# Key-side angle matmuls split into two 64-row tiles with a matching feature column order, and column-tiled turn subtraction in every unit

A Trainium2 kernel in raw Bass, reviewed for correctness before it was run.

## The reference

~~~python
import numpy as np
import jax
import jax.numpy as jnp
def _softmax(x, axis=-1):
    return jax.nn.softmax(x, axis=axis)
def _gelu(x):
    return jax.nn.gelu(x, approximate=True)
def _silu(x):
    return jax.nn.silu(x)
def _sigmoid(x):
    return jax.nn.sigmoid(x)
def _layernorm(x, axis=-1, eps=1e-05):
    m = jnp.mean(x, axis=axis, keepdims=True)
    v = jnp.var(x, axis=axis, keepdims=True)
    return (x - m) / jnp.sqrt(v + eps)
def _scatter_add(tgt, idx, src, axis=0):
    return tgt.at[idx].add(src)
def _segment_sum(src, seg, n):
    return jax.ops.segment_sum(src, seg, n)
kernel_name = 'mk_seq_postln_d1_jaxref_r8_811099'
def setup_inputs(seed: int=0):
    np.random.seed(seed)
    _w = jnp.asarray
    def _L0_attn_setup():
        import jax, jax.numpy as jnp
        import numpy as np
        import math
        D_MODEL = 128
        N_HEAD = 16
        D_HEAD = D_MODEL // N_HEAD
        D_KMAP = 128
        B, L = (4, 512)
        def _fourier_kernel(x, proj_mat):
            p = jnp.einsum('blhd,dm->blhm', x, proj_mat) / math.sqrt(D_HEAD)
            return jnp.concatenate([jnp.cos(p), jnp.sin(p)], axis=-1) / math.sqrt(D_KMAP)
        key = jax.random.key(seed)
        ks = jax.random.split(key, 10)
        s = 1.0 / math.sqrt(D_MODEL)
        inp = {'x': jax.random.normal(ks[0], (B, L, D_MODEL), dtype=jnp.float32), 'proj_mat': jax.random.normal(ks[1], (D_HEAD, D_KMAP), dtype=jnp.float32), 'Wq': jax.random.uniform(ks[2], (D_MODEL, D_MODEL), minval=-s, maxval=s), 'bq': jax.random.uniform(ks[3], (D_MODEL,), minval=-s, maxval=s), 'Wk': jax.random.uniform(ks[4], (D_MODEL, D_MODEL), minval=-s, maxval=s), 'bk': jax.random.uniform(ks[5], (D_MODEL,), minval=-s, maxval=s), 'Wv': jax.random.uniform(ks[6], (D_MODEL, D_MODEL), minval=-s, maxval=s), 'bv': jax.random.uniform(ks[7], (D_MODEL,), minval=-s, maxval=s), 'Wo': jax.random.uniform(ks[8], (D_MODEL, D_MODEL), minval=-s, maxval=s), 'bo': jax.random.uniform(ks[9], (D_MODEL,), minval=-s, maxval=s)}
        return inp
    _L0_attn_in = _L0_attn_setup()
    def _L0_ffn_setup():
        import jax, jax.numpy as jnp
        import numpy as np
        B, S, D = (4, 256, 128)
        EXP = 4
        H = EXP * D
        E = 8
        TOP_K = 2
        key = jax.random.key(seed)
        ks = jax.random.split(key, 8)
        scale1 = 1.0 / np.sqrt(D)
        scale2 = 1.0 / np.sqrt(H)
        x = jax.random.normal(ks[0], (B, S, D), dtype=jnp.float32)
        W1 = jax.random.uniform(ks[1], (E, D, H), jnp.float32, -scale1, scale1)
        b1 = jax.random.uniform(ks[2], (E, H), jnp.float32, -scale1, scale1)
        W2 = jax.random.uniform(ks[3], (E, H, D), jnp.float32, -scale2, scale2)
        b2 = jax.random.uniform(ks[4], (E, D), jnp.float32, -scale2, scale2)
        Wr = jax.random.uniform(ks[5], (D, E), jnp.float32, -scale1, scale1)
        br = jax.random.uniform(ks[6], (E,), jnp.float32, -scale1, scale1)
        return {'input_emb': x, 'W1': W1, 'b1': b1, 'W2': W2, 'b2': b2, 'Wr': Wr, 'br': br}
    _L0_ffn_in = _L0_ffn_setup()
    _d = {'L0_attn_x': _L0_attn_in['x'], 'L0_attn_proj_mat': _L0_attn_in['proj_mat'], 'L0_attn_Wq': _L0_attn_in['Wq'], 'L0_attn_bq': _L0_attn_in['bq'], 'L0_attn_Wk': _L0_attn_in['Wk'], 'L0_attn_bk': _L0_attn_in['bk'], 'L0_attn_Wv': _L0_attn_in['Wv'], 'L0_attn_bv': _L0_attn_in['bv'], 'L0_attn_Wo': _L0_attn_in['Wo'], 'L0_attn_bo': _L0_attn_in['bo'], 'L0_ffn_W1': _L0_ffn_in['W1'], 'L0_ffn_b1': _L0_ffn_in['b1'], 'L0_ffn_W2': _L0_ffn_in['W2'], 'L0_ffn_b2': _L0_ffn_in['b2'], 'L0_ffn_Wr': _L0_ffn_in['Wr'], 'L0_ffn_br': _L0_ffn_in['br']}
    _x0 = _d['L0_attn_x']
    _d['L0_attn_x'] = jax.random.normal(jax.random.fold_in(jax.random.key(seed), 1), (8, 512, 128), dtype=_x0.dtype)
    del _x0
    return _d
def reference(L0_attn_x, L0_attn_proj_mat, L0_attn_Wq, L0_attn_bq, L0_attn_Wk, L0_attn_bk, L0_attn_Wv, L0_attn_bv, L0_attn_Wo, L0_attn_bo, L0_ffn_W1, L0_ffn_b1, L0_ffn_W2, L0_ffn_b2, L0_ffn_Wr, L0_ffn_br):
    def _L0_attn_ref(x, proj_mat, Wq, bq, Wk, bk, Wv, bv, Wo, bo):
        import jax, jax.numpy as jnp
        import numpy as np
        import math
        D_MODEL = 128
        N_HEAD = 16
        D_HEAD = D_MODEL // N_HEAD
        D_KMAP = 128
        B, L = (4, 512)
        def _fourier_kernel(x, proj_mat):
            p = jnp.einsum('blhd,dm->blhm', x, proj_mat) / math.sqrt(D_HEAD)
            return jnp.concatenate([jnp.cos(p), jnp.sin(p)], axis=-1) / math.sqrt(D_KMAP)
        Bv, Lv, _ = x.shape
        q = (x @ Wq.T + bq).reshape(Bv, Lv, N_HEAD, D_HEAD)
        k = (x @ Wk.T + bk).reshape(Bv, Lv, N_HEAD, D_HEAD)
        v = (x @ Wv.T + bv).reshape(Bv, Lv, N_HEAD, D_HEAD)
        q_prime = _fourier_kernel(q, proj_mat)
        k_prime = _fourier_kernel(k, proj_mat)
        kv = jnp.einsum('blhm,blhd->bhmd', k_prime, v)
        out = jnp.einsum('blhm,bhmd->blhd', q_prime, kv)
        out = out.reshape(Bv, Lv, D_MODEL)
        return out @ Wo.T + bo
    def _L0_ffn_ref(input_emb, W1, b1, W2, b2, Wr, br):
        import jax, jax.numpy as jnp
        import numpy as np
        B, S, D = (4, 256, 128)
        EXP = 4
        H = EXP * D
        E = 8
        TOP_K = 2
        logits = jnp.einsum('bsd,de->bse', input_emb, Wr) + br
        route_w = jax.nn.softmax(logits, axis=-1)
        _, topk_idx = jax.lax.top_k(route_w, TOP_K)
        mask = jax.nn.one_hot(topk_idx, E, dtype=route_w.dtype).sum(-2)
        routed = route_w * mask
        routed = routed / routed.sum(axis=-1, keepdims=True)
        h = jax.nn.relu(jnp.einsum('bsd,edh->ebsh', input_emb, W1) + b1[:, None, None, :])
        expert_out = jnp.einsum('ebsh,ehd->ebsd', h, W2) + b2[:, None, None, :]
        return jnp.einsum('bse,ebsd->bsd', routed, expert_out)
    x = L0_attn_x
    x = _layernorm(x + _L0_attn_ref(x, L0_attn_proj_mat, L0_attn_Wq, L0_attn_bq, L0_attn_Wk, L0_attn_bk, L0_attn_Wv, L0_attn_bv, L0_attn_Wo, L0_attn_bo), axis=-1)
    x = _layernorm(x + _L0_ffn_ref(x, L0_ffn_W1, L0_ffn_b1, L0_ffn_W2, L0_ffn_b2, L0_ffn_Wr, L0_ffn_br), axis=-1)
    return x
_drawn_inputs = setup_inputs
def setup_inputs(seed=0):
    import zlib
    import numpy as np
    out = dict(_drawn_inputs(seed))
    spreads = {}
    factors = {'L0_attn_bq': 3.339,
     'L0_attn_bk': 2.935,
     'L0_attn_bo': 7.401,
     'L0_ffn_b1': 3.505,
     'L0_ffn_b2': 3.053}
    for name, (base, spread) in spreads.items():
        noise = np.random.default_rng([zlib.crc32(name.encode()), seed]).standard_normal(out[name].shape)
        drawn = base * np.exp(spread * noise) if base else spread * noise
        out[name] = jnp.asarray(drawn.astype(out[name].dtype))
    for name, factor in factors.items():
        out[name] = (out[name] * factor).astype(out[name].dtype)
    return out
~~~

## The kernel before

This version passed the check below.

Parts that the change does not touch are left out, as marked.

~~~python
import math
from contextlib import ExitStack
import concourse.bass as bass
from concourse import mybir
F32 = mybir.dt.float32
U32 = mybir.dt.uint32
BF16 = mybir.dt.bfloat16
F32R = mybir.dt.float32r
F16 = mybir.dt.float16
ALU = mybir.AluOpType
ACT = mybir.ActivationFunctionType
AX = mybir.AxisListType
P = 128
BATCH, LEN = 8, 512
LT = LEN // P
TILES = BATCH * LT
HEADS, DH = 16, 8
HG = 4
G = HEADS // HG
PADH = P // G
FEAT = 128
PARTS = 2
SPL = PARTS * PARTS
BO_PARTS = 3
PADW = PADH + DH
STK = SPL * G * DH
EXP, HID, HT = 8, 512, 4
UC = 1024
UNITS = 2 * HG * G * LEN // UC
HALF = UNITS // 2
RING = 3
KV_STEP = [4, 5, 6, 7, 8, 9, 10, 11]
KV_LAST = [5, 5, 6, 7, 8, 9, 10, 11]
N_WLOADS = 12
N_SETUP = 5
BO_STEPS = 10
POOL_SQ = (1, 3, 8, 12)
ACT_SQ = (7, 9, 11, 14)
TURN = 1.0 / (2.0 * math.pi * math.sqrt(DH))
MAGIC = 12582912.0
TWO_PI = 6.2831850051879883
EPS = 1e-5
KV_SCALE = 1.0 / FEAT
MAGIC_LAST = 0.5 - 1.0 / 256
TOPK = 2
ROWS = BATCH * LEN
REGION = ROWS + P
XW = P + 3
N_TILES = 72
RUN = 71
UNROLL = 8
RING_X = UNROLL
QUAD = UNROLL // 2
AHEAD = 2
SEND_LAG = 3
AT_W1, AT_B2, AT_B1 = HID, 2 * HID, 2 * HID + P
WROW = AT_B1 + HT
W_RING = 4
NOW = WROW - AT_W1
EARLY_TILES = 40
EARLY_BATCHES = 6
BIAS_E = EXP // 2
ADDS_ON_DVE = (0, 1, 2, 3, 5, 15, 16, 24, 25, 26, 27, 28, 29, 30, 31, 32)
SENDS_AT = 24
READS_AT = 4
SUMS_ON_PE = (4, 6, 7)
LAST_CUT = 3
def slot(phase, u):
    return (UNITS * phase + u) % RING
DVE_SQ = tuple(u for u in range(UNITS) if u not in POOL_SQ + ACT_SQ)
def before(u, whose):
    return sum(x in whose for x in range(u))
def build(nc, x, proj, Wq, bq, Wk, bk, Wv, bv, Wo, bo, W1, b1, W2, b2, Wr, br,
          c_ident, c_negi, c_mask, c_iota, c_base, c_tile, c_tri, c_tok, c_pad, out):
    parts_dram = nc.dram_tensor("parts_dram", [BATCH, 2, HEADS, PARTS, PARTS, DH, LEN], F32).ap()
    routed_dram = nc.dram_tensor("routed_dram", [(EXP + 1) * REGION, XW], F32).ap()
    expert_dram = nc.dram_tensor("expert_dram", [TOPK * ROWS + N_TILES * P, P], F32).ap()
    x_rows = x.rearrange("b (p t) d -> b p t d", t=LT)
    out_rows = out.rearrange("b (p t) d -> b p t d", t=LT)
    ctx = ExitStack()
    with ctx:
        def sb(name, shape, dt=F32):
            return ctx.enter_context(nc.sbuf_tensor(name, shape, dt))
        def sem(name):
            return ctx.enter_context(nc.semaphore(name))
        ident = sb("ident", [P, P])
        negi = sb("negi", [P, P], F16)
        mask = sb("mask", [P, G])
        is_part = sb("is_part", [P, PARTS])
        w_raw = sb("w_raw", [P, 4, P])
        wo_perm = sb("wo_perm", [P, P])
        wT = sb("wT", [P, 3, P])
        woT = sb("woT", [P, P])
        bqk = sb("bqk", [2, P])
        bqk_t = sb("bqk_t", [P, 2])
        bv_raw = sb("bv_raw", [P, P])
        bv_bc = sb("bv_bc", [P, LT, P])
        bo_bc = sb("bo_bc", [P, P])
        pr = sb("pr", [STK, FEAT])
        pr_high = sb("pr_high", [STK, FEAT], F32R)
        pr_part = sb("pr_part", [STK, FEAT])
        proj_stk = sb("proj_stk", [STK, G, FEAT], F32R)
        wr_s = sb("wr_s", [P, EXP])
        br_bc = sb("br_bc", [P, EXP])
        iota = sb("iota", [P, EXP])
        base = sb("base", [P, EXP])
        base_0 = sb("base_0", [P, EXP])
        tile_no = sb("tile_no", [P, N_TILES])
        tri = sb("tri", [P, P], F16)
        ones_b = sb("ones_b", [P, P], F16)
        part_32 = sb("part_32", [P, 1])
        pad_rows = sb("pad_rows", [P, XW])
        rows_s = sb("rows_s", [P, LT, XW])
        ends_u = sb("ends_u", [P, EXP], U32)
        xr_T = sb("xr_T", [P, LEN])
        lg = sb("lg", [P, LT, EXP])
# ... lines 117 to 136 left out
        parts = sb("parts", [P, 2, PARTS, LEN], F32R)
        stk = sb("stk", [STK, 2, HG, LEN], F32R)
        experts = sb("experts", [P, EXP, WROW])
        sel = sb("sel", [P, PARTS, STK], F32R)
        v_pad = sb("v_pad", [P, LT, G, HG * PADW])
        turns = sb("turns", [P, 2, UC], F16)
        feats = sb("feats", [P, HALF, 2, UC])
        kvT = sb("kvT", [P, 2, FEAT])
        x_sum = sb("x_sum", [P, 2, 2])
        bv_col = sb("bv_col", [P, 1])
# ... lines 147 to 158 left out
        def take(n):
            free_at[0] += n
            return fflat[:, free_at[0] - n:free_at[0]]
        fflat_early = HALF // 2 * 2 * UC
        w_now = take(W_RING * NOW).rearrange("p (r n) -> p r n", r=W_RING)
        xg = take(RING_X * XW).rearrange("p (r n) -> p r n", r=RING_X)
# ... lines 165 to 177 left out
        def cut(n):
            table_at[0] += n
            return tflat[:, table_at[0] - n:table_at[0]]
        ended = cut(EARLY_TILES * EXP).rearrange("p (i e) -> p i e", i=EARLY_TILES)
        tiles_f = cut(8 * EXP).rearrange("p (k e) -> p k e", k=8)
# ... lines 183 to 193 left out
        ang = ctx.enter_context(nc.psum_tensor("ang", [P, 3, UC], F32))
        misc = ctx.enter_context(nc.psum_tensor("misc", [P, 2, 512], F32))
# ... lines 196 to 221 left out
        def wait(eng, name, per, b, off):
            sm = s[name] if isinstance(name, str) else name
            if isinstance(b, int):
                if per * b + off > 0:
                    eng.wait_ge(sm, per * b + off)
            else:
                eng.wait_ge(sm, b * per + off)
        def hold(eng, name, per, b, off):
# ... lines 230 to 232 left out
        def added(eng, n):
            on_dve = sum(t in ADDS_ON_DVE for t in range(n + 1))
            if n in ADDS_ON_DVE:
                eng.wait_ge(s["xb_v"], on_dve)
            else:
                eng.wait_ge(s["xb_p"], n + 1 - on_dve)
        def back(i, r, n):
            return (i, r - n) if r >= n else (i - 1, r - n + UNROLL)
        def dense(pads):
            return pads.rearrange("p n (a w) -> p n a w", a=HG)[:, :, :, 0:DH]
        tile8 = [P, LT, EXP]
        def sum_parts(n):
            return (slice(0, LAST_CUT), slice(LAST_CUT, LT)) if n == BATCH - 1 else (slice(0, LT),)
        def sum_at(n, part):
            bank = banks[SUMS_ON_PE.index(n) + (part.start > 0)]
            return bank[:, part.start * P:part.stop * P]
        def summed_rows(n, t):
            if n not in SUMS_ON_PE:
                return y_back[:, n, 0, t, :]
            bank = banks[SUMS_ON_PE.index(n) + (n == BATCH - 1 and t >= LAST_CUT)]
            return bank[:, t * P:(t + 1) * P]
        def over(v, shape):
            return v.broadcast_to(shape)
        def tile_steps(steps):
            for n in range(RUN + SEND_LAG):
                steps(n, *divmod(n, UNROLL))
        def entries(engine, table, i, most):
            cols = table[0:1, i * UNROLL:(i + 1) * UNROLL] if isinstance(i, int) \
                else table[0:1, bass.ds(i * UNROLL, UNROLL)]
            return nc.values_load_multi_w_load_instructions(cols, engines=[engine], min_val=0, max_val=most)[1]
        def entry(engine, n):
            return nc.values_load_multi_w_load_instructions(tab_e[0:1, n:n + 1], engines=[engine], min_val=0,
                                                            max_val=EXP - 1)[1][0]
        def expert(x_e):
            return experts[:, bass.ds(x_e, 1), :].rearrange("p a n -> p (a n)")
        def sequences(body):
            for b in range(BATCH):
# ... lines 270 to 274 left out
        def x_of(b):
            return x_all[:, b * LT:(b + 1) * LT, :]
        @block.sync
        def _(sp):
            sp.dma_start(w_raw[:, 0, :], Wk).then_inc(s["k_in"], 16)
            sp.dma_start(w_raw[:, 1, :], Wq).then_inc(s["qv_in"], 16)
            sp.dma_start(pr[:, :], proj.unsqueeze(0).broadcast_to([G * SPL, DH, FEAT])).then_inc(s["proj_in"], 16)
            sp.dma_start(w_raw[:, 2, :], Wv).then_inc(s["qv_in"], 16)
            for dst, src in (
# ... lines 284 to 287 left out
            def write(b, side):
# ... lines 289 to 293 left out
                hold(sp, "parts_out", 32 * SPL, b, 16 * SPL * (side + 1))
            def read(b, side, hg):
                hold(sp, "angles", UNITS, b, HALF * side + 2 * hg + 2 - UNITS)
                rows = parts_dram[b, side].rearrange("(a g) j i d n -> a (g j i d) n", a=HG)
                sp.dma_start(stk[:, side, hg, :].bitcast(F32), rows[hg]).then_inc(stk_in[side][hg], 16)
            def at_unit(b, u):
                hold(sp, "angles", UNITS, b, u + 1)
            def load_x(b):
                sp.dma_start(x_of(b), x_rows[b]).then_inc(x_rows_in[b], 16)
            load_x(1)
            for side in range(2):
                write(0, side)
                for hg in range(HG):
                    if side or hg:
                        read(0, side, hg)
            for b in range(2, BATCH):
                load_x(b)
# ... lines 311 to 328 left out
            def second_side(b):
                for hg in range(HG):
                    at_unit(b, READS_AT + hg)
                    read(b, 1, hg)
                    if hg and b < BATCH - 1:
                        load_expert(3 * (b - 1) + hg - 1)
            def next_batch(b):
                write(b, 0)
                read(b, 0, 0)
                read(b, 0, 1)
                write(b, 1)
                for hg in range(2, HG):
                    at_unit(b - 1, 10 + hg)
                    read(b, 0, hg)
            for b in range(1, BATCH):
                if b > 1:
# ... lines 345 to 348 left out
            sp.wait_ge(s["tab_ok"], 2)
            rows = entries(mybir.EngineType.SP, tab_row, 0, (EXP + 1) * REGION - P)
            sp.wait_ge(s["scattered"], 16 * TOPK * LT * EARLY_BATCHES)
            sp.wait_ge(s["out_mm"], HG * (BATCH - 1) + HG // 2)
# ... lines 353 to 358 left out
            for r in range(UNROLL):
                load_tile(0, r, rows[r])
            for i in range(1, N_TILES // UNROLL):
                if i == EARLY_TILES // UNROLL:
# ... lines 363 to 369 left out
                    sp.wait_ge(s["pads_in"], 16 * (EXP + 1))
                rows = entries(mybir.EngineType.SP, tab_row, i, (EXP + 1) * REGION - P)
                for r in range(UNROLL):
                    load_tile(i, r, rows[r])
            for r in range(UNROLL):
                sp.wait_ge(y_sem[r], 16 * ((RUN - r + UNROLL - 1) // UNROLL))
# ... lines 376 to 386 left out
        def _(pe):
# ... lines 388 to 398 left out
            def project(side, bank, b, *free):
                wait(pe, "xT_ev", 1, b, 1)
                wait(pe, *free)
                pe.matmul(misc[:, bank, :], wT[:, side, :], xT[:, :], start=True, stop=True)\
                    .then_inc(s["kq"[side] + "_mm"], 1)
            def v_product(b, bank, *free):
                wait(pe, *free)
                for t in range(LT):
                    mm = pe.matmul(misc[:, bank, t * P:(t + 1) * P], xT[:, t * P:(t + 1) * P], wT[:, 2, :],
                                   start=True, stop=True)
                mm.then_inc(s["v_mm"], 1)
            x_T(0)
            pe.wait_ge(s["qv_in"], 32)
            for i in (1, 2):
                mm = pe.transpose(raw_bank[1][:, (i - 1) * P:i * P], w_raw[:, i, :], ident[:, :])
            mm.then_inc(s["raw_T"], 1)
            project(0, 1, 0, "raw_ev", 0, 0, 1)
            project(1, 0, 0, "raw_ev", 0, 0, 2)
            pe.wait_ge(s["negi_in"], 16)
            def wo_turn():
                pe.wait_ge(s["pad_ok"], 1)
                pe.wait_ge(s["xT_ev"], 2)
                pe.transpose(misc[:, 0, 0:P], wo_perm[:, :], ident[:, :])
                pe.wait_ge(s["b1_in"], 16)
                pe.transpose(misc[:, 0, P:P + EXP * HT], b1_raw[:, :], ident[0:EXP * HT, 0:EXP * HT])\
                    .then_inc(s["raw_T"], 1)
            def first_heads(i):
                if i == 0:
                    pe.wait_ge(s["sel_ok"], 1)
                    pe.wait_ge(s["raw_ev"], 2)
                    pe.wait_ge(s["k_ev"], 1)
                else:
                    pe.wait_ge(s["split"], 1)
                mm = pe.matmul(sel_out, sel[:, i, :], parts[:, 0, i, :], start=(i == 0), stop=(i == PARTS - 1))
                if i == PARTS - 1:
                    mm.then_inc(s["sel_mm"], 1)
            def angles(b, ph, u):
                side, hg, half = u // HALF, u % HALF // 2, u % 2
                if b == 0 and u < 2:
                    pe.wait_ge(s["sel_ev"], u + 1)
                elif u == 0:
                    wait(pe, stk_in[0][0], 16, b, 0)
                elif half == 0:
                    wait(pe, stk_in[side][hg], 16, b, 16)
                wait(pe, "sines", UNITS, b, u - RING + 1)
                a = ang[:, slot(ph, u), :]
                if side == 0:
                    for t in range(2):
                        tok = (2 * half + t) * P
                        mm = pe.matmul(a[:, t * 512:(t + 1) * 512], stk[:, 0, hg, tok:tok + P],
                                       proj_stk[:, :, :].rearrange("p g m -> p (g m)"),
                                       start=True, stop=False, skip_group_check=True)
                else:
                    for t in range(2):
                        g = 2 * half + t
                        rows = slice(g * PADH, (g + 1) * PADH)
                        mm = pe.matmul(a[:, t * 512:(t + 1) * 512], proj_stk[rows, g, :], stk[rows, 1, hg, :],
                                       start=True, stop=False, skip_group_check=True)
                mm.then_inc(s["angles"], 1)
            def reduce_turns(b, ph, u):
                wait(pe, "rounded", UNITS, b, u + 1)
                tiles = [slice(32 * i, 32 * i + 32) for i in range(G)] if HALF <= u < UNITS - 1 else [slice(0, P)]
                for t in range(2):
                    for cols in tiles:
                        mm = pe.matmul(ang[cols, slot(ph, u), t * 512:(t + 1) * 512], negi[:, cols],
                                       turns[:, u % 2, t * 512:(t + 1) * 512], start=False, stop=True,
                                       skip_group_check=True)
                mm.then_inc(s["reduced"], 1)
            def squared(b, u):
                wait(pe, "sq_v", len(DVE_SQ), b, before(u + 1, DVE_SQ))
                wait(pe, "sq_p", len(POOL_SQ), b, before(u + 1, POOL_SQ))
                wait(pe, "sq_a", len(ACT_SQ), b, before(u + 1, ACT_SQ))
            def kv_product(b, u, *free):
                hg, half = u // 2, u % 2
                squared(b, u)
                if u == 0:
                    wait(pe, "v_ev", 1, b, 1)
                    wait(pe, *free)
                for t in range(2):
                    for g in range(G):
                        at = (t * G + g) * FEAT
                        mm = pe.matmul(misc[32 * g:32 * g + 32, 0, 0:2 * FEAT].rearrange("p (a m) -> p a m", a=2),
                                       v_pad[:, 2 * half + t, g, hg * PADH:(hg + 1) * PADH],
                                       feats[:, u, :, at:at + FEAT],
                                       start=(u == 0 and t == 0), stop=(u == HALF - 1 and t == 1),
                                       skip_group_check=True)
                mm.then_inc(s["kvT_mm"], 1)
            def v_total(b, *free):
                wait(pe, *free)
                pe.matmul(misc[:, 1, P:P + 2], wT[:, 2, :], x_sum[:, b % 2, :], start=True, stop=True,
                          skip_group_check=True).then_inc(s["v_sum_mm"], 1)
            def kv_turn(b):
                wait(pe, "kvT_ev", 1, b, 1)
                for a in range(2):
                    mm = pe.transpose(misc[:, 0, a * P:(a + 1) * P], kvT[:, a, :], ident[:, :])
                mm.then_inc(s["kv_mm"], 1)
            def out_product(b, hg, a, *free):
                u = HALF + 2 * hg
                if a == 0:
                    wait(pe, "sines", UNITS, b, u + 2)
                else:
                    squared(b, u + 1)
                if hg == 0 and a == 0:
                    wait(pe, "kv_ev", 1, b, 1)
                    wait(pe, *free)
                for g in range(G):
                    mm = pe.matmul(misc[32 * g:32 * g + 32, 1, :], kv_pad[:, a, g, hg * PADH:(hg + 1) * PADH],
                                   feats[:, 2 * hg + g // 2, a, (g % 2) * LEN:(g % 2 + 1) * LEN],
                                   start=(hg == 0 and a == 0), stop=(hg == HG - 1 and a == 1),
                                   skip_group_check=True)
                if a == 1:
                    mm.then_inc(s["out_mm"], 1)
            def wo_product(b):
                wait(pe, "out_ev", 1, b, 1)
                pe.wait_ge(s["bo_ok"], BO_STEPS)
                pe.matmul(misc[:, 1, :].rearrange("p (t d) -> p t d", t=LT), ones_3[:, :],
                          bo_3[:, :].unsqueeze(1).broadcast_to([2 * PADH + 1, LT, P]),
                          start=True, stop=False, skip_group_check=True)
                for t in range(LT):
                    mm = pe.matmul(misc[:, 1, t * P:(t + 1) * P], outT[:, t * P:(t + 1) * P], woT[:, :],
                                   start=False, stop=(t == LT - 1), skip_group_check=True)
                mm.then_inc(s["wo_mm"], 1)
            def rows_T(b, *free):
                wait(pe, "xn_ok", 1, b, 1)
                wait(pe, *free)
                for t in range(LT):
                    mm = pe.transpose(misc[:, 1, t * P:(t + 1) * P], rows_s[:, t, 0:P], ident[:, :])
                mm.then_inc(s["xr_mm"], 1)
            def logits(b, *free):
                wait(pe, "xr_ev", 1, b, 1)
                wait(pe, *free)
                for t in range(LT):
                    mm = pe.matmul(misc[:, 1, t * EXP:(t + 1) * EXP], xr_T[:, t * P:(t + 1) * P], wr_s[:, :],
                                   start=True, stop=True)
                mm.then_inc(s["lg_mm"], 1)
            def ranks(b, *free):
# ... lines 535 to 537 left out
                n = LT * EXP
                pe.matmul(o[:, 0:n], tri[:, :], picks[:, :], start=True, stop=False, skip_group_check=True)
                for t in range(1, LT):
                    pe.matmul(o[:, t * EXP:n], ones_b[:, :], picks[:, 0:n - t * EXP],
                              start=False, stop=False, skip_group_check=True)
                for t in range(LT):
                    mm = pe.matmul(o[:, n:n + EXP], ones_b[:, :], picks[:, t * EXP:(t + 1) * EXP],
                                   start=False, stop=(t == LT - 1), skip_group_check=True)
                mm.then_inc(s["rk_mm"], 1)
            def bias_partial(h, *free):
# ... lines 548 to 550 left out
                for x_e in range(h * BIAS_E, (h + 1) * BIAS_E):
                    at = (x_e % BIAS_E) * P
                    for j in range(HT):
                        b1_col = b1_s[:, x_e * HT + j:x_e * HT + j + 1]
                        mm = pe.matmul(misc[32 * j:32 * j + 32, 0, at:at + P], b1_col.broadcast_to([P, 32]),
                                       experts[:, x_e, j * P:(j + 1) * P],
                                       start=True, stop=True, skip_group_check=True)
                mm.then_inc(s["bp_mm"], 1)
            def bias_final(h, *free):
                pe.wait_ge(s["bp_ev"], h + 1)
                wait(pe, *free)
                pe.matmul(misc[:, 1, :], part_32[:, :].broadcast_to([P, P]), bias_part[h], start=True, stop=True)\
                    .then_inc(s["b2_mm"], 1)
            def body(b, ph):
                first = isinstance(b, int) and b == 0
                last = isinstance(b, int) and b == BATCH - 1
                for u in range(UNITS):
                    angles(b, ph, u)
                    if not (first and u == 0):
# ... lines 570 to 574 left out
                    if u == 1 and not last:
                        x_T(b + 1, *(("q_ev", 1, b, 1) if first else ("v_ev", 1, b, 1)))
                    if first and u == 3:
                        wo_turn()
# ... lines 579 to 584 left out
                    if last and u in (6, 7):
                        bias_final(u - 6, *(("y_ok", 1, b, 0) if u == 6 else ("b2_ok", 1, 0, 1)))
                    if last and u == 2:
                        bias_partial(1, "bp_ev", 1, 0, 1)
                    for step in (k for k, at in enumerate(KV_LAST if last else KV_STEP) if at == u):
                        kv_product(b, step, *(("raw_ev", 1, b, 3) if first else ("bp_ev", 1, 0, 2) if last
                                                             else ("xT_ev", 1, b, 2)))
                    if u == 4 and not first:
                        wo_product(b - 1)
                    if u == 6 and not last:
                        project(0, 1, b + 1, *(("v_ev", 1, b, 1) if first else ("y_ok", 1, b, 0)))
                    if u == 7 and not last:
                        project(1, 1, b + 1, "k_ev", 1, b, 2)
                    if u == 8 and not first:
                        rows_T(b - 1, *(("b2_ok", 1, 0, 2) if last else ("q_ev", 1, b, 2)))
                    if u == 9:
                        v_total(b, *(("q_ev", 1, b, 2) if first else ("xr_ev", 1, b, 0)))
                        if not first:
                            logits(b - 1, "xr_ev", 1, b, 0)
# ... lines 604 to 607 left out
                    if u == 13:
                        out_product(b, 0, 0, *(("q_ev", 1, b, 2) if first else ("based", 1, b, 0)))
                        out_product(b, 0, 1)
                    if u == 14:
# ... lines 612 to 622 left out
            def x_turn(i, r):
                wait(pe, x_in_sem[r % RING_X], 16, i, 16 * (r // RING_X) + 16)
                wait(pe, "xT_e", UNROLL, i, r - 1)
                if i == 0 and r < 2:
                    pe.wait_ge(s["sines"], UNITS * BATCH - 1)
                pe.transpose(xT_bank[r % 2][:, 0:P], xg[:, r % RING_X, 0:P], ident[:, :]).then_inc(s["xT_t"], 1)
            def first_layer(i, r):
# ... lines 630 to 632 left out
                if i == 0 and r < 2:
                    pe.wait_ge(s["sines"], UNITS * BATCH)
                for j in range(HT):
                    mm = pe.matmul(h_bank[r % 2][:, j * P:(j + 1) * P], w_now[:, r % W_RING, j * P:(j + 1) * P],
                                   xgT[:, r % 2, :], start=True, stop=True)
                mm.then_inc(s["h_t"], 1)
            def second_layer(i, r, x_e):
# ... lines 640 to 686 left out
        def _(act):
# ... lines 688 to 700 left out
            def sines(b, ph, u):
                wait(act, "reduced", UNITS, b, u + 1)
                if u < HALF:
                    wait(act, "out_mm", HG, b, u // 2 + 1 - HG)
                else:
                    wait(act, "kvT_mm", HALF, b, u - HALF + 1)
                a = ang[:, slot(ph, u), :]
                f = feats[:, u % HALF, :, :]
                act.activation(f[:, 0, :], a, ACT.Sin, scale=TWO_PI)
                act.activation(f[:, 1, :], a, ACT.Sin, scale=TWO_PI / 2).then_inc(s["sines"], 1)
            def square(b, u):
                if u % UNITS not in ACT_SQ:
                    return
                wait(act, "sines", UNITS, b, u + 1)
                f = feats[:, u % HALF, 1, :]
                act.activation(f, f, ACT.Square).then_inc(s["sq_a"], 1)
            def rows_evac(b):
# ... lines 718 to 746 left out
            for half in range(2):
                at = slice(half * LEN // 2, (half + 1) * LEN // 2)
                act.activation(stk[:, 0, 0, at], sel_out[:, at], ACT.Copy).then_inc(s["sel_ev"], 1)
            def body(b, ph):
                first = isinstance(b, int) and b == 0
                last = isinstance(b, int) and b == BATCH - 1
                for u in range(UNITS):
                    if last and u in (1, 3):
                        bias_evac(u // 2)
# ... lines 756 to 778 left out
            def gates(i, q):
                at = slice(q * QUAD, (q + 1) * QUAD)
                wait(act, "gap_ok", TOPK, i, q + 1)
                wait(act, "y_e", UNROLL, i, (q - 1) * QUAD)
                act.activation(gate[:, at, :], gap[:, at, :], ACT.Sigmoid, scale=2.0).then_inc(s["gate_ok"], 1)
                wait(act, "gate_ok", TOPK, i, q + 1)
            def scale_input(i, r):
# ... lines 786 to 806 left out
            def final_norm(n):
                act.wait_ge(s["fin_shift"], n + 1)
                for t in range(LAST_CUT if n == BATCH - 1 else 0, LT):
                    ins = act.activation(y_back[:, n, 1, t, :], summed_rows(n, t), ACT.Identity,
                                         bias=shift_f[:, n, t:t + 1], scale=rstd_f[:, n, t:t + 1])
# ... lines 812 to 815 left out
        def _(dve):
# ... lines 817 to 834 left out
            for i in range(PARTS):
                rows = sel[:, i, :].rearrange("p (g j i d) -> p i j g d", g=G, j=PARTS, i=PARTS)[:, i, :, :, :]
                ins = dve.tensor_copy(rows, over(heads, [P, PARTS, G, DH]))
            ins.then_inc(s["sel_ok"], 1)
            dve.wait_ge(s["raw_T"], 1)
# ... lines 840 to 859 left out
            chain(dve.scalar_tensor_tensor(out=pr_part[:, :], in0=pr[:, :], scalar=is_part[:, 1:2],
                                           in1=pr_part[:, :], op0=ALU.mult, op1=ALU.add))
            block = [STK, G, FEAT]
            chain(dve.tensor_tensor(proj_stk[:, :, :], over(pr_part[:, :].unsqueeze(1), block),
                                    over(mask[:, :].unsqueeze(2), block), ALU.mult))
            assert n_set[0] == N_SETUP
# ... lines 866 to 878 left out
            def round_turns(b, ph, u):
                wait(dve, "angles", UNITS, b, u + 1)
                wait(dve, "reduced", UNITS, b, u - 1)
                dve.tensor_scalar(turns[:, u % 2, :], ang[:, slot(ph, u), :], MAGIC, -MAGIC, ALU.add, ALU.add)\
                    .then_inc(s["rounded"], 1)
            def square(b, u):
                if u % UNITS not in DVE_SQ:
                    return
                wait(dve, "sines", UNITS, b, u + 1)
                f = feats[:, u % HALF, 1, :]
                dve.tensor_tensor(f, f, f, ALU.mult).then_inc(s["sq_v"], 1)
            def v_total_evac(b):
# ... lines 891 to 894 left out
            def kvT_evac(b):
                wait(dve, "kvT_mm", HALF, b, HALF)
                wait(dve, "v_sum_ok", 1, b, 1)
                dve.tensor_scalar(kvT[:, 1, :], misc[:, 0, FEAT:2 * FEAT], 4.0, v_sum[:, :], ALU.mult, ALU.add)
                dve.tensor_copy(kvT[:, 0, :], misc[:, 0, 0:FEAT]).then_inc(s["kvT_ev"], 1)
            def kv_evac(b):
                wait(dve, "kv_mm", 1, b, 1)
# ... lines 902 to 1004 left out
            def late_sum_4():
                add_shifted(cum_a, cum_b, 4)
            late = (slice(None), slice(0, late_n))
            late_cube = [P, late_n, EXP]
            def late_ends():
# ... lines 1010 to 1029 left out
            LAST_ROUND = ((7, bias_add), (8, bias_add))
            BEFORE_ROUND = ((6, moments), (10, take_logits))
            AFTER_ROUND = ((5, residual), (10, largest), (12, take_ranks), (12, move_base))
            AFTER_SQUARE = ((5, statistics), (10, which), (13, slot_numbers))
            def body(b, ph):
                first = isinstance(b, int) and b == 0
                last = isinstance(b, int) and b == BATCH - 1
                for u in range(UNITS):
                    for step, piece in (() if first else BEFORE_ROUND):
                        if u == step:
                            piece(b - 1)
                    for step, piece in (LAST_ROUND if last else ()):
                        if u == step:
                            piece(u - LAST_ROUND[0][0])
# ... lines 1044 to 1048 left out
                    if u == 12:
                        kv_evac(b)
                    for step, piece in (() if first else AFTER_ROUND):
                        if u == step:
                            piece(b - 1)
                    if u == 14:
                        c_evac(b)
                    if not (first and u < 2):
                        square(b, u - 2)
                    for step, piece in (() if first else AFTER_SQUARE):
                        if u == step:
                            piece(b - 1)
# ... lines 1061 to 1075 left out
            LAST_PIECES = ((1, residual), (2, statistics), (3, moments), (12, take_logits), (13, largest), (14, which),
                           (19, take_ranks), (20, move_base), (22, slot_numbers))
            LATE_TABLE = ((21, late_counts), (23, late_gains), (24, late_sums), (25, late_sum_4), (25, late_ends),
# ... lines 1079 to 1091 left out
            def targets(i, q):
                at = slice(q * QUAD, (q + 1) * QUAD)
                now = 2 * QUAD * i + q * QUAD
                cols = (lambda v: v[:, now:now + QUAD].unsqueeze(2)) if isinstance(now, int) \
                    else (lambda v: v[:, bass.ds(now, QUAD)].unsqueeze(2))
                for r in range(q * QUAD, (q + 1) * QUAD):
                    wait(dve, x_in_sem[r], 16, i, 16)
                    wait(dve, y_sem[r], 16, i, -16)
                wait(dve, "gate_ok", TOPK, i, q + 1 - TOPK)
                dve.tensor_tensor(first_pick[:, at, :], xg[:, at, P:P + 1], cols(e_w), ALU.is_equal)
                dve.scalar_tensor_tensor(out=spare[:, at, :], in0=xg[:, at, P:P + 1], scalar=0.0, in1=cols(spare_f),
                                         op0=ALU.is_lt, op1=ALU.mult).then_inc(s["pick1"], 1)
                wait(dve, "pick1", TOPK, i, q + 1)
                dve.scalar_tensor_tensor(out=gap[:, at, :], in0=first_pick[:, at, :], scalar=-0.5,
                                         in1=xg[:, at, P + 2:XW], op0=ALU.add, op1=ALU.mult).then_inc(s["gap_ok"], 1)
                wait(dve, "gap_ok", TOPK, i, q + 1)
                dve.scalar_tensor_tensor(out=first_pick[:, at, :], in0=first_pick[:, at, :], scalar=-float(ROWS),
                                         in1=xg[:, at, P + 1:P + 2], op0=ALU.mult, op1=ALU.add)\
                    .then_inc(s["pick2"], 1)
                wait(dve, "pick2", TOPK, i, q + 1)
                to = slice(at.start + i % 2 * UNROLL, at.stop + i % 2 * UNROLL)
                dve.tensor_tensor(y_at[:, to, :], first_pick[:, at, :], spare[:, at, :], ALU.add)\
                    .then_inc(s["y_at_ok"], 1)
            def output(i, r):
# ... lines 1116 to 1152 left out
            for n in range(BATCH):
                if n in SUMS_ON_PE:
                    dve.wait_ge(s["sum_mm"], SUMS_ON_PE.index(n) + 1)
                else:
                    dve.wait_ge(y_in_sem[n], 32)
                    dve.tensor_tensor(y_back[:, n, 0, :, :], y_back[:, n, 0, :, :], y_back[:, n, 1, :, :], ALU.add)\
# ... lines 1159 to 1175 left out
        def _(pool):
            pool.memset(v_pad[:, :, :, :], 0.0).then_inc(s["v_zero"], 1)
            pool.memset(kv_pad[:, :, :, :], 0.0).then_inc(s["v_zero"], 1)
            def square(b, u):
                if u % UNITS not in POOL_SQ:
                    return
                wait(pool, "sines", UNITS, b, u + 1)
                f = feats[:, u % HALF, 1, :]
                pool.tensor_tensor(f, f, f, ALU.mult).then_inc(s["sq_p"], 1)
            def rsqrt(per, n, base):
# ... lines 1186 to 1209 left out
            def bo_parts():
                mid, low = slice(PADH, 2 * PADH), slice(2 * PADH, 2 * PADH + 1)
                some = slice(0, 2 * PADH + 1)
                bo_step(pool.memset(ones_3[:, :], 0.0))
# ... lines 1214 to 1269 left out
            EARLY_TABLE = ((3, early_counts), (5, early_sums), (7, early_ends), (8, early_starts), (12, early_table))
# ... lines 1271 to 1309 left out
            def slots_of_picks(b):
# ... lines 1311 to 1313 left out
                ins.then_inc(s["slotk_ok"], 1)
            def send_rows(b, k, tiles=range(LT)):
                hold(pool, "slots_ok", 1, b, 1)
                hold(pool, "meta", 1, b, 1)
# ... lines 1318 to 1358 left out
_INS = ["attn_x", "attn_proj_mat", "attn_Wq", "attn_bq", "attn_Wk", "attn_bk", "attn_Wv", "attn_bv", "attn_Wo",
# ... lines 1360 to 1374 left out
def kernel(**inputs):
# ... lines 1376 to 1383 left out
    for name, a in every:
        arrays[name] = a
        args.append(nc.dram_tensor(name, a.shape, _mybir.dt.from_np(a.dtype), kind="ExternalInput").ap())
    args.append(nc.dram_tensor("out", (BATCH, LEN, P), F32, kind="ExternalOutput").ap())
# ... lines 1388 to 1391 left out
~~~

## The change

The key-side angle product multiplies a 128-row stack by a block-diagonal projection, so most of each contraction is zeros. The change issues it as two 64-row halves, each covering two head groups. The halves sit in different row groups of the PE array and write different PSUM banks, so they can overlap. The helper `k_at` names the resulting column order, and the KV product reads through it. The whole-turn subtraction now always uses four 32-column tiles, as most query-side units already did.

~~~diff
--- before.py
+++ after.py
@@ -67,8 +67,10 @@
 LAST_CUT = 3
 def slot(phase, u):
     return (UNITS * phase + u) % RING
 DVE_SQ = tuple(u for u in range(UNITS) if u not in POOL_SQ + ACT_SQ)
+def k_at(t, g):
+    return ((g // 2) * 4 + t * 2 + g % 2) * FEAT
 def before(u, whose):
     return sum(x in whose for x in range(u))
 def build(nc, x, proj, Wq, bq, Wk, bk, Wv, bv, Wo, bo, W1, b1, W2, b2, Wr, br,
           c_ident, c_negi, c_mask, c_iota, c_base, c_tile, c_tri, c_tok, c_pad, out):
@@ -444,11 +446,13 @@
                 a = ang[:, slot(ph, u), :]
                 if side == 0:
                     for t in range(2):
                         tok = (2 * half + t) * P
-                        mm = pe.matmul(a[:, t * 512:(t + 1) * 512], stk[:, 0, hg, tok:tok + P],
-                                       proj_stk[:, :, :].rearrange("p g m -> p (g m)"),
-                                       start=True, stop=False, skip_group_check=True)
+                        for pair in range(2):
+                            rows, at = slice(pair * 64, pair * 64 + 64), k_at(t, 2 * pair)
+                            mm = pe.matmul(a[:, at:at + 2 * FEAT], stk[rows, 0, hg, tok:tok + P],
+                                           proj_stk[rows, 2 * pair:2 * pair + 2, :].rearrange("p g m -> p (g m)"),
+                                           start=(t == 0), stop=False, skip_group_check=True)
                 else:
                     for t in range(2):
                         g = 2 * half + t
                         rows = slice(g * PADH, (g + 1) * PADH)
@@ -456,11 +460,10 @@
                                        start=True, stop=False, skip_group_check=True)
                 mm.then_inc(s["angles"], 1)
             def reduce_turns(b, ph, u):
                 wait(pe, "rounded", UNITS, b, u + 1)
-                tiles = [slice(32 * i, 32 * i + 32) for i in range(G)] if HALF <= u < UNITS - 1 else [slice(0, P)]
                 for t in range(2):
-                    for cols in tiles:
+                    for cols in [slice(32 * i, 32 * i + 32) for i in range(G)]:
                         mm = pe.matmul(ang[cols, slot(ph, u), t * 512:(t + 1) * 512], negi[:, cols],
                                        turns[:, u % 2, t * 512:(t + 1) * 512], start=False, stop=True,
                                        skip_group_check=True)
                 mm.then_inc(s["reduced"], 1)
@@ -475,9 +478,9 @@
                     wait(pe, "v_ev", 1, b, 1)
                     wait(pe, *free)
                 for t in range(2):
                     for g in range(G):
-                        at = (t * G + g) * FEAT
+                        at = k_at(t, g)
                         mm = pe.matmul(misc[32 * g:32 * g + 32, 0, 0:2 * FEAT].rearrange("p (a m) -> p a m", a=2),
                                        v_pad[:, 2 * half + t, g, hg * PADH:(hg + 1) * PADH],
                                        feats[:, u, :, at:at + FEAT],
                                        start=(u == 0 and t == 0), stop=(u == HALF - 1 and t == 1),
~~~

## The check

The check is the build for the chip, then a run in the instruction-level simulator with its race detector on. The run must end, and the outputs must be finite and agree with the reference within bounds. The ways it can end:

A. it passes
B. a data race: two accesses to the same memory (SBUF, PSUM or DRAM) that nothing orders, a PSUM bank conflict among them
C. a semaphore race: a wait that different increments can meet, or an increment or clear that is not ordered with a wait and can change what the wait sees
D. deadlock or hang: instructions wait on each other for ever, whether the build finds the cycle, the simulator stops, or the run times out
E. NaN or inf turns up in an output or on the way
F. wrong values: finite, but they differ from the reference by more than the check allows
G. a read of memory that was never written or still holds another tile's data, or an access out of bounds
H. the build refuses the kernel: no space, an operand or instruction that the hardware rules do not allow, or a check of the builder such as low-precision accumulation
I. the chip stops the program with an error

## The review, before the run

**PSUM written bits in `ang` (least trusted).** The old code used `start=True` for each 512-column half. The new code uses `start=(t == 0)`, so the `t == 1` matmuls rely on bits cleared by another matmul.
- A slot is `UC = 1024` fp32, which is two banks. `k_at(t, 2 * pair)` is `pair*512 + t*256`.
- Pair 0 writes columns 0–255 and then 256–511 of the first bank. Pair 1 writes 512–767 and then 768–1023 of the second.
- Each bank therefore gets one starting matmul, issued first, with M = 128 covering all four quadrants.
- The Trainium skill's PSUM page says a starting matmul clears the bits of the whole 2 KiB bank on the quadrants it writes. The `t == 1` write thus finds clear bits and overwrites.
- The unchanged `ranks` code already relies on this. It starts on `o[:, 0:n]` and then writes `o[:, n:n + EXP]` with `start=False`.
- Had `start=True` been kept on `t == 1`, it would have cleared the bits of the `t == 0` columns, and the later subtraction would have overwritten them. The new flag avoids that.

After the four matmuls all 1024 columns have their bits set, so `reduce_turns` with `start=False` accumulates everywhere.

**Row tiles and banks.** Different row tiles may overlap in the array and must not write one bank and quadrant together. Rows 0–63 always write the slot's first bank and rows 64–127 the second. The neighbouring `reduce_turns`, `kv_product` and `out_product` contract over all 128 rows. The partial-row transpose in `wo_turn` writes `misc`, not `ang`.

**Operand legality.**
- `stk[rows, 0, hg, ...]` and `proj_stk[rows, ...]` both start at partition 0 or 64 with K = 64, M = 128 and N = 256.
- `(g m)` merges because g has stride `FEAT`.
- Side 1 already runs F32R row tiles at 0, 32, 64 and 96 with M = 128.
- The output starts at partition 0 and stays inside one bank.

**Values.** Rows are ordered `(g j i d)` with `PADH = 32` rows per group. Rows 64·pair to 64·pair+63 hold exactly groups 2·pair and 2·pair+1. Every dropped row is zeroed by `mask` in those columns, and the mask still zeroes the other group within the pair. Nothing nonzero is lost.

**Feature layout.** The second group of a pair lands 128 columns later. `k_at(t, g) = ((g // 2) * 4 + t * 2 + g % 2) * FEAT` gives the same place. For t=1, g=3 it is 7·128 = 896; the writer puts it at 512 + 256 + 128 = 896. For t=0, g=2 both give 512. `v_pad[:, 2 * half + t, g, ...]` pairs with `tok = (2 * half + t) * P`. Rounding, `sines` and `square` are elementwise over the whole slot. `out_product` reads side-1 units, whose layout is unchanged.

**Turn subtraction.** Eight matmuls cover the same 128 × 1024 area. `negi[:, cols]` with `ang[cols, ...]` gives the same product as the full-width form if `negi` is a negative identity. Units 8–14 already ran it, including output partition 96. Unit 15 and units 0–7 add no new operand form.

**Semaphores.** `angles` still rises once per unit on the last matmul, and `reduced` likewise. The skill's TensorE page says matmuls across tiles complete in issue order, so the last increment covers the earlier ones. Side 1 and the old units 8–14 used that pattern. No wait count changes, so these stay valid:
- the DVE wait on `angles` at `u + 1`;
- the ACT wait on `reduced` at `u + 1`;
- the PE wait on `sines` at `u - RING + 1`;
- the reuse of `turns` after `reduced` at `u - 1`;
- the `stk` refill guarded by `hold(sp, "angles", ...)`.

**Uninitialised reads.** In batch 0, units 0 and 1 still wait on `sel_ev`, which covers all `stk` partitions for their 256 tokens. No new buffer exists. `rows` and `at` are local to `angles`, and `k_at` is defined after `FEAT`.

**Numerics.** Only exact zeros leave the sums, so at most the accumulation order could shift.

Remaining risk: a builder rule on 64-row F32R tiles, or a stricter view of the `start=False` write.

Chances: A 91%, B 2%, C 0.5%, D 0.5%, E 0.5%, F 3%, G 0.5%, H 1.5%, I 0.5%.

Forecast: A.

## The result

The version passed the check. It also gave the right result on a Trainium2 chip.

## An earlier try

An earlier version of this change failed with a data race:

~~~text
PsumBankConflict: PSUM bank conflict (core 0): PE WRITE(ang) and the earlier PE WRITE(ang) both use PSUM bank 0, partitions 0-31, and nothing orders them: the earlier instruction is PE instruction #17 and engine PE is only synchronized with PE instructions through #16. PSUM collision: two Tensor Engine matmuls from different row tiles (stationary operands at SBUF partitions 0 and 32, tiling mode 32x128) write the same PSUM bank quadrant (partitions 0-127 and 0-127) without ordering. The PE array runs different row tiles of one tiling mode concurrently; on trn2 this is NRT error 1004 (PSUM_COLLISION) at 4 or more fp32 columns per matmul and silently wrong sums at 1-2 columns. Order the two with a semaphore wait, or put them on different banks. (neuron-cc's scheduler fences such pairs, in a pass concourse does not run; Tile serializes the accesses to each PSUM bank.)
Prior Instruction I-1758 :  PE Matmult wait:S[sel_ev]>=1 out=[dt.float32@ang_set:[[3072, 128], [1, 128]]] in=[dt.float32r@proj_stk_set:[[512, 32], [1, 128]], dt.float32r@stk_set:[[4096, 32], [1, 128]]] start_tensor_calc=True stop_tensor_calc=False tile_size=(32, 128) tile_position=(0, 0) 
[cut]
~~~

From that version to this one:

~~~diff
--- before.py
+++ after.py
@@ -62,18 +62,20 @@
 BIAS_E = EXP // 2
 ADDS_ON_DVE = (0, 1, 2, 3, 5, 15, 16, 24, 25, 26, 27, 28, 29, 30, 31, 32)
 SENDS_AT = 24
 READS_AT = 4
 SUMS_ON_PE = (4, 6, 7)
 LAST_CUT = 3
 def slot(phase, u):
     return (UNITS * phase + u) % RING
 DVE_SQ = tuple(u for u in range(UNITS) if u not in POOL_SQ + ACT_SQ)
+def k_at(t, g):
+    return ((g // 2) * 4 + t * 2 + g % 2) * FEAT
 def before(u, whose):
     return sum(x in whose for x in range(u))
 def build(nc, x, proj, Wq, bq, Wk, bk, Wv, bv, Wo, bo, W1, b1, W2, b2, Wr, br,
           c_ident, c_negi, c_mask, c_iota, c_base, c_tile, c_tri, c_tok, c_pad, out):
     parts_dram = nc.dram_tensor("parts_dram", [BATCH, 2, HEADS, PARTS, PARTS, DH, LEN], F32).ap()
     routed_dram = nc.dram_tensor("routed_dram", [(EXP + 1) * REGION, XW], F32).ap()
     expert_dram = nc.dram_tensor("expert_dram", [TOPK * ROWS + N_TILES * P, P], F32).ap()
     x_rows = x.rearrange("b (p t) d -> b p t d", t=LT)
     out_rows = out.rearrange("b (p t) d -> b p t d", t=LT)
@@ -437,24 +439,25 @@
                 if b == 0 and u < 2:
                     pe.wait_ge(s["sel_ev"], u + 1)
                 elif u == 0:
                     wait(pe, stk_in[0][0], 16, b, 0)
                 elif half == 0:
                     wait(pe, stk_in[side][hg], 16, b, 16)
                 wait(pe, "sines", UNITS, b, u - RING + 1)
                 a = ang[:, slot(ph, u), :]
                 if side == 0:
-                    for g, t in [(0, 0), (0, 1)] + [(g, t) for t in range(2) for g in range(1, G)]:
+                    for t in range(2):
                         tok = (2 * half + t) * P
-                        rows = slice(g * PADH, (g + 1) * PADH)
-                        at = (t * G + g) * FEAT
-                        mm = pe.matmul(a[:, at:at + FEAT], stk[rows, 0, hg, tok:tok + P], proj_stk[rows, g, :],
-                                       start=(g == 0), stop=False, skip_group_check=True)
+                        for pair in range(2):
+                            rows, at = slice(pair * 64, pair * 64 + 64), k_at(t, 2 * pair)
+                            mm = pe.matmul(a[:, at:at + 2 * FEAT], stk[rows, 0, hg, tok:tok + P],
+                                           proj_stk[rows, 2 * pair:2 * pair + 2, :].rearrange("p g m -> p (g m)"),
+                                           start=(t == 0), stop=False, skip_group_check=True)
                 else:
                     for t in range(2):
                         g = 2 * half + t
                         rows = slice(g * PADH, (g + 1) * PADH)
                         mm = pe.matmul(a[:, t * 512:(t + 1) * 512], proj_stk[rows, g, :], stk[rows, 1, hg, :],
                                        start=True, stop=False, skip_group_check=True)
                 mm.then_inc(s["angles"], 1)
             def reduce_turns(b, ph, u):
                 wait(pe, "rounded", UNITS, b, u + 1)
@@ -470,19 +473,19 @@
                 wait(pe, "sq_a", len(ACT_SQ), b, before(u + 1, ACT_SQ))
             def kv_product(b, u, *free):
                 hg, half = u // 2, u % 2
                 squared(b, u)
                 if u == 0:
                     wait(pe, "v_ev", 1, b, 1)
                     wait(pe, *free)
                 for t in range(2):
                     for g in range(G):
-                        at = (t * G + g) * FEAT
+                        at = k_at(t, g)
                         mm = pe.matmul(misc[32 * g:32 * g + 32, 0, 0:2 * FEAT].rearrange("p (a m) -> p a m", a=2),
                                        v_pad[:, 2 * half + t, g, hg * PADH:(hg + 1) * PADH],
                                        feats[:, u, :, at:at + FEAT],
                                        start=(u == 0 and t == 0), stop=(u == HALF - 1 and t == 1),
                                        skip_group_check=True)
                 mm.then_inc(s["kvT_mm"], 1)
             def v_total(b, *free):
                 wait(pe, *free)
                 pe.matmul(misc[:, 1, P:P + 2], wT[:, 2, :], x_sum[:, b % 2, :], start=True, stop=True,
~~~

## Which parts matter

Each of these was run through the same check:

- the change without its part at lines 448 to 450 (from `mm = pe.matmul(a[:, t * 512:(t + 1) * 512], stk[:, 0, hg, tok:tok + P]`) of the kernel before: gave wrong values ("output 0 (8, 512, 128): relative error 1.044e-01 (under 2e-2 is asked for); farthest at (0, 355, 79): -0.7247960567474365 for -1.4098256826400757")
- the change without its part at lines 460 to 462 (from `tiles = [slice(32 * i, 32 * i + 32) for i in range(G)] if HALF <= u < `) of the kernel before: passed the check

## Why

**Row tiles and banks.** This place decides the case, and the earlier try shows the failure.

That try issued 32-row tiles in the order `[(0, 0), (0, 1)] + [(g, t) for t in range(2) for g in range(1, G)]`, at column `at = (t * G + g) * FEAT`. For t=0 the four groups land at 0, 128, 256 and 384. All four lie in one 512-column bank, although they come from four different row tiles.

The tool stopped on "stationary operands at SBUF partitions 0 and 32, tiling mode 32x128", both in PSUM bank 0. The printed prior instruction waits on `sel_ev` at 1, so it is batch 0, unit 0, with g=0 and t=0. Its partner starts at partition 32 in the same bank, which is g=1, t=0, the third matmul in that order. No wait stands between the two, and PE program order does not count as one here.

In this version a slot holds two banks, and `rows, at = slice(pair * 64, pair * 64 + 64), k_at(t, 2 * pair)` gives each row tile its own:
- pair 0 writes columns 0–255 and 256–511, the first bank;
- pair 1 writes 512–767 and 768–1023, the second bank.

The two writes that share a bank come from the same row tile. Keeping the natural order, `t * 512 + pair * 256`, would have put both pairs into one bank and met the rule the tool names. That slip was not run.

**Other users of the same slot.** `wait(pe, "rounded", UNITS, b, u + 1)` places the subtraction behind the VectorE rounding, which itself waits on `angles`. `wait(pe, "sines", UNITS, b, u - RING + 1)` places the next use of the slot, three units later, behind ScalarE's reads.

**Column order.** The new order is safe only because the reader follows it. The run that kept the old angle matmuls beside the new `at = k_at(t, g)` in `kv_product` gave a relative error of 1.044e-01.

The arithmetic shows why. The old writer placed (t, g) at `t*512 + g*128`. The reader would fetch (0,2) from 512, where (1,0) had been written. It would fetch (0,3) from 640, (1,0) from 256 and (1,1) from 384. Four of the eight blocks come from another token tile and head group. The values stay finite and every buffer is written, so only the comparison catches it. The opposite omission, new writer with old reader, was not run.

**Written bits.** Each bank receives two matmuls in side 0. With `start=(t == 0)` the first clears the bank's bits and sets those of its own 256 columns. The second finds clear bits and overwrites. `reduce_turns` then adds with `start=False` over all columns.

With `start=True` on both, the t=1 matmul would clear the bits of the t=0 columns. The subtraction would then replace those angles with the negated turns. With `start=False` on both, the angles would add onto the slot's previous contents wherever the bits are still set. Neither was run. Both outcomes follow from the written-bit rules of the page that the review cites.

**Contraction.** Each half keeps two groups of `PADH = 32` rows. The product with `mask` makes the other groups' columns zero. The old full-height form and the new halves both pass, which fits.

**Turn subtraction.** The version without the part at lines 460 to 462 also passes. The four 32-column tiles are therefore not needed for correctness in units 0–7 and 15. Whether they or the split save time is not shown.

## On a chip

This version gave the right result on a Trainium2 chip, so the row-tile and bank placement caused no wrong result there in the run made. In general a simulator pass relies on its model of concurrent row tiles and written bits; the Trainium skill's PSUM page says the chip does not guard the bit rules, and that a mistake shows only as wrong numbers.

## The review in hindsight

The forecast was right. The deciding step was "Rows 0–63 always write the slot's first bank and rows 64–127 the second." This is the property the earlier try lacked, and the review got it from `pair*512 + t*256`. Its block check for t=0, g=2, 512 on both sides, covers the pairing whose loss gave 1.044e-01 in the run with a part left out. Its check for t=1, g=3 does not, because the old writer also put that block at 896.

The review gave least trust to the written bits, while the failure that actually occurred in the earlier try was the row-tile bank conflict, which got a short paragraph. That paragraph also did not name the waits that separate a slot's 64-row writes from the other matmuls on the slot. `wait(pe, "rounded", UNITS, b, u + 1)` and the `sines` wait do this; the review listed the `sines` wait only under counts.

## What to carry to other kernels

When a matmul is split along its contraction into row tiles, list the bank each row tile writes. Different row tiles of one tiling mode that write the same partition quadrants, with no wait or explicit drain between them, need different banks, and program order on PE does not replace that. If the output columns are permuted to achieve it, compute writer and reader offsets for every index pair, because a mismatch can yield finite wrong values. When several matmuls then write different columns of the same bank and quadrants, and a later matmul accumulates onto all of those columns, a start flag on any but the first one issued there clears the bits of the columns already written. Check also that the first one covers every quadrant that the others write.
